# A change to a kernel

A Trainium2 kernel in raw Bass. Each change is traced through the code before it is run; then its result is given, and at the end why.

## The inputs

The reference program's inputs, by name, type and shape:

~~~text
x: float32 [8, 256, 128]
ctx_1024: float32 [8, 256, 128]
mask_BxS2_ik0: int32 [8, 256]
mask_BxSxS2_fk1: float32 [8, 256, 256]
L0_attn_Wq: float32 [128, 128]
L0_attn_Wk: float32 [128, 128]
L0_attn_Wv: float32 [128, 128]
L0_attn_Wo: float32 [128, 128]
L0_xattn_Wq: float32 [128, 128]
L0_xattn_bq: float32 [128]
L0_xattn_Wk: float32 [128, 128]
L0_xattn_bk: float32 [128]
L0_xattn_Wv: float32 [128, 128]
L0_xattn_bv: float32 [128]
L0_xattn_Wo: float32 [128, 128]
L0_xattn_bo: float32 [128]
L0_ffn_w_gate: float32 [512, 128]
L0_ffn_w_up: float32 [512, 128]
L0_ffn_w_down: float32 [128, 512]
L1_attn_norm_w: float32 [4, 128]
L1_attn_norm_b: float32 [4, 128]
L1_attn_in_proj_w: float32 [4, 128, 512]
L1_attn_conv_w: float32 [4, 256, 4]
L1_attn_conv_b: float32 [4, 256]
L1_attn_xproj_w: float32 [4, 256, 96]
L1_attn_dtproj_w: float32 [4, 64, 256]
L1_attn_dtproj_b: float32 [4, 256]
L1_attn_A_log: float32 [4, 256, 16]
L1_attn_skip_D: float32 [4, 256]
L1_attn_out_proj_w: float32 [4, 256, 128]
L1_attn_fn_w: float32 [128]
L1_attn_fn_b: float32 [128]
L1_xattn_w_q: float32 [16, 128, 64]
L1_xattn_w_k: float32 [16, 128, 64]
L1_xattn_w_v: float32 [16, 128, 64]
L1_xattn_w_o: float32 [16, 64, 128]
L1_ffn_router_w: float32 [8, 128]
L1_ffn_router_b: float32 [8]
L1_ffn_expert_w: float32 [8, 128, 128]
L1_ffn_expert_b: float32 [8, 128]
~~~

## The kernel

This version passes the check below. Parts that the changes do not touch are left out, as marked.

~~~python
from contextlib import ExitStack
import concourse.bass as bass
from concourse import mybir
ALU = mybir.AluOpType
ACT = mybir.ActivationFunctionType
AX = mybir.AxisListType
F32 = mybir.dt.float32
BF16 = mybir.dt.bfloat16
I32 = mybir.dt.int32
ds = bass.ds
P = 128
B = 8
L = 256
T = B * L
NT = T // P
CH = 512
HALF = 1024
HB = HALF // L
NH = 16
# ... lines 20 to 27 left out
NE = 8
# ... lines 29 to 34 left out
    def sb(self, name, shape, dt=F32):
        return self.ctx.enter_context(self.nc.sbuf_tensor(name, shape, dt))
# ... lines 37 to 47 left out
    def sb(self, name, shape, dt=F32):
        return self.ctx.enter_context(self.nc.sbuf_tensor(f"{self.name}_{name}", shape, dt))
# ... lines 50 to 91 left out
def load_stage(c, g):
    nc = c.nc
    with Stage(c, "load") as s:
# ... lines 95 to 108 left out
        turned = s.sem("turned")
        copied_act, copied_dve = s.sem("copied_act"), s.sem("copied_dve")
        sums, mean_done, step, ternary = s.sem("sums"), s.sem("mean_done"), s.sem("step"), s.sem("ternary")
# ... lines 112 to 227 left out
def norm_stage(c, name, src, dst, gain=None, bias=None, add_to=None):
    nc = c.nc
    with Stage(c, name) as s:
# ... lines 231 to 233 left out
        centred, squared, var_done, lnv_done, rstd_done, scaled, done = c.norm_sems
        base = 4 * c.norms
        c.norms += 1
        with nc.Block() as block:
# ... lines 238 to 247 left out
            def _(act):
# ... lines 249 to 251 left out
                for h in range(4):
                    act.wait_ge(var_done, base + h + 1)
                    act.activation(lnv[:, h * CH:(h + 1) * CH], c.ps[:, 4 + h, :], ACT.Ln,
                                   bias=c.eps[:, 0:1]).then_inc(lnv_done, 1)
                for h in range(4):
                    act.wait_ge(lnv_done, base + h + 1)
                    act.activation(rstd[:, h * CH:(h + 1) * CH], lnv[:, h * CH:(h + 1) * CH], ACT.Exp,
                                   scale=-0.5).then_inc(rstd_done, 1)
# ... lines 260 to 272 left out
def linear_attention_stage(c):
    nc = c.nc
    D = P // NH
    RS = 8
    GRP = 4
    NG = NH // GRP
    def head(n):
        return 4 * (n % 4) + n // 4
    with Stage(c, "la") as s:
# ... lines 282 to 292 left out
        mine = s.sb("mine", [P, NH])
# ... lines 294 to 307 left out
        with nc.Block() as block:
# ... lines 309 to 327 left out
            def _(pe):
                def project(b, p, first):
                    pe.wait_ge(x_in, b + 1)
                    if not first:
                        pe.wait_ge(feat, b)
                        pe.wait_ge(v_done, b)
                    for k in range(2):
                        mm = pe.matmul(c.ps[:, 6, k * L:(k + 1) * L], c.wqk[:, k, :], xb[:, p, :], start=True, stop=True)
                    mm.then_inc(proj, 1)
                    for t in range(2):
                        mm = pe.matmul(c.ps[:, 7, t * P:(t + 1) * P], xb[:, p, t * P:(t + 1) * P], c.wvo[:, 0, :],
                                       start=True, stop=True)
                    mm.then_inc(v_proj, 1)
# ... lines 341 to 346 left out
                def score(b, p, n, first):
                    h = head(n)
                    bank = c.ps[:, n % 2, :]
                    pe.wait_ge(qm_done, b * NH + n + 1)
                    if n >= 2 or not first:
                        pe.wait_ge(sc_done, b * NH + n - 1)
                    pe.matmul(bank[:, 0:L], qk[:, p, 1, 0:P], qm[:, p, h, :], start=True, stop=True)
                    pe.matmul(bank[:, L:L + P], qk[:, p, 1, P:L], qm[:, p, h, P:L],
                              start=True, stop=True).then_inc(scores, 1)
                def weigh(b, p, g, fresh):
                    if g == 0:
                        pe.wait_ge(v_done, b + 1)
                        if not fresh:
                            pe.wait_ge(scaled, b - 1)
                    pe.wait_ge(sc_done, b * NH + (g + 1) * GRP)
                    for kt in range(2):
                        for n in range(g * GRP, (g + 1) * GRP):
                            h = head(n)
                            i, a = h // 4, h % 4
                            mm = pe.matmul(c.ps[32 * i:32 * i + 32, 2 + p, kt * P:L], v[:, p, kt, i, 32 * a:32 * a + 32],
                                           sc[:, n % RS, 0:L] if kt == 0 else sc[:, n % RS, L:L + P],
                                           start=(g == 0 and kt == 0), stop=(g == NG - 1 and kt == 1),
                                           skip_group_check=True)
                    mm.then_inc(pv, 1)
                def out_projection(b, fresh):
                    pe.wait_ge(on_done, b)
                    if not fresh:
                        pe.wait_ge(x_done, b - 1)
                    pe.matmul(c.ps[:, 5, 0:L], c.wvo[:, 1, :], on[:, :], start=True, stop=True).then_inc(out_done, 1)
                pe.wait_ge(made, 11)
                project(0, 0, True)
                denominator(0, True)
                def body(b, p, fresh, first, last):
                    for n in range(NH):
                        score(b, p, n, first)
                        if n == 1 and not first:
                            weigh(b - 1, 1 - p, NG - 1, True)
                        if n == 3 and not last:
                            project(b + 1, 1 - p, False)
                        if n == 6 and not first:
                            out_projection(b, fresh)
                        if n > GRP and n % GRP == 1:
                            weigh(b, p, n // GRP - 1, fresh)
                        if n == 12 and not last:
                            denominator(b + 1, False)
                looped(pe, body)
                weigh(B - 1, 1, NG - 1, True)
                out_projection(B, False)
            @block.scalar
            def _(act):
                def copy_x(b, p, fresh):
                    if not fresh:
                        act.wait_ge(v_proj, b - 1)
                    act.activation(xb[:, p, :], c.xn[:, ds(b * L, L)], ACT.Copy).then_inc(x_in, 1)
                def prepare(b, p, fresh):
                    act.wait_ge(low_done, b + 1)
                    act.activation(low[:, :], low[:, :], ACT.Exp).then_inc(exp_done, 1)
                    act.wait_ge(v_proj, b + 1)
                    if not fresh:
                        act.wait_ge(pv, b * NG - NG)
                    act.activation(v[:, p, :, :, :].rearrange("p t i (a c) -> p (t i) a c", c=40)[:, :, :, 0:D],
                                   c.ps[:, 7, 0:L].rearrange("p (i a d) -> p i a d", a=4, d=D), ACT.Copy).then_inc(v_done, 1)
                    act.wait_ge(feat, b + 1)
                    if not fresh:
                        act.wait_ge(scores, b * NH - NH)
                    for n in range(NH):
                        h = head(n)
                        act.activation(qm[:, p, h, :], qk[:, p, 0, :], ACT.Copy, scale=mine[:, h:h + 1]).then_inc(qm_done, 1)
# ... lines 415 to 422 left out
                with act.Fori(1, B // 2 - 1) as i:
# ... lines 424 to 426 left out
                prepare(B - 1, 1, False)
            @block.vector
            def _(dve):
# ... lines 430 to 432 left out
                def features(b, p):
                    dve.wait_ge(exp_done, b + 1)
# ... lines 435 to 437 left out
                    dve.tensor_tensor_scan(cum[:, :], ones[:, :], qk[:, p, 1, :], 0.0, ALU.mult, ALU.add).then_inc(cum_done, 1)
                    dve.wait_ge(cum_done, b + 1)
                    dve.tensor_tensor(qc[:, :], qk[:, p, 0, :], cum[:, :], ALU.mult).then_inc(qc_done, 1)
                def invert(b, p):
                    dve.wait_ge(den_done, b + 1)
                    dve.reciprocal(rec[:, p, :], c.ps[:, 4, 0:L]).then_inc(rec_done, 1)
                def keep_causal(b, n, first):
                    dve.wait_ge(scores, b * NH + n + 1)
                    if n >= RS or not first:
                        dve.wait_ge(pv, b * NG + (n - RS) // GRP + 1)
                    dve.tensor_tensor(sc[:, n % RS, :], c.ps[:, n % 2, 0:3 * P], tri[:, :, :].rearrange("p a q -> p (a q)"),
                                      ALU.mult).then_inc(sc_done, 1)
                def divide(b, p):
                    dve.wait_ge(pv, b * NG + NG)
                    dve.wait_ge(rec_done, b + 1)
                    dve.tensor_tensor(on[:, :], c.ps[:, 2 + p, 0:L], rec[:, p, :], ALU.mult).then_inc(scaled, 1)
                    dve.wait_ge(scaled, b + 1)
                    dve.tensor_scalar(on[:, :], on[:, :], 1e-12, None, ALU.add).then_inc(on_done, 1)
                def finish(b):
                    dve.wait_ge(out_done, b + 1)
                    dve.tensor_tensor(c.xT[:, ds(b * L, L)], c.xT[:, ds(b * L, L)], c.ps[:, 5, 0:L],
                                      ALU.add).then_inc(x_done, 1)
# ... lines 460 to 462 left out
                invert(0, 0)
                def body(b, p, fresh, first, last):
                    for n in range(NH):
                        keep_causal(b, n, first)
                        if n == 2 and not first:
                            divide(b - 1, 1 - p)
                        if n == 4 and not last:
                            negative_part(b + 1)
                        if n == 7 and not first:
                            finish(b - 1)
                        if n == 8 and not last:
                            features(b + 1, 1 - p)
                        if n == 13 and not last:
                            invert(b + 1, 1 - p)
                looped(dve, body)
                divide(B - 1, 1)
                finish(B - 1)
def cross_attention_stage(c, name, D, masked_rows, weights):
    nc = c.nc
    small = not masked_rows
    W = NH * D
    OG = W // P
    QB = max(1, OG // 2)
    NQK = 2 * QB
    NV = max(1, 2 * W // CH)
    NP = NQK + NV
    GRP = 4 if small else 2
    NG = NH // GRP
# ... lines 491 to 507 stand in the diff
        pr = s.sb("pr", [P, RP, 2, L])
# ... lines 509 to 540 stand in the diff
                def _(sp):
                    for w, src in zip((wq, wk, wv), weights[0:3]):
                        sp.dma_start(w[:, :].rearrange("e (n d) -> e n d", d=D),
                                     src.rearrange("n e d -> e n d")).then_inc(w_in, 16)
                    sp.dma_start(wo[:, :].rearrange("p (g e) -> p g e", e=P),
                                 weights[3].rearrange("(g a) d e -> (a d) g e", a=2)).then_inc(w_in, 16)
                    sp.dma_start(m[:, :, :], c.mask1.rearrange("b (t p) k -> p (b t) k", p=P)).then_inc(mask_in, 16)
            @block.gpsimd
            def _(pool):
                if small:
                    pool.memset(v[:, :, :, :], 0.0).then_inc(consts, 1)
                    pool.memset(mine[:, :], 1.0).then_inc(consts, 1)
                    pool.wait_ge(consts, 2)
                    pool.affine_select(out=mine[:, :], in_=mine[:, :], compare_op=ALU.is_ge, fill=0.0, base=0,
                                       pattern=[[-D, NH]], channel_multiplier=1).then_inc(consts, 1)
                    pool.wait_ge(consts, 3)
                    pool.affine_select(out=mine[:, :], in_=mine[:, :], compare_op=ALU.is_ge, fill=0.0, base=D - 1,
# ... lines 558 to 564 stand in the diff
                        pool.tensor_tensor(pr[:, r, :, :], pr[:, r, :, :],
                                           rec[:, r, :].unsqueeze(2).broadcast_to([P, 2, L]), ALU.mult).then_inc(pr_done, 1)
                looped(pool, body)
            @block.tensor
# ... lines 569 to 580 stand in the diff
                            gr = 2 * (n % QB) + j
                            mm = pe.matmul(bank[:, j * L:(j + 1) * L], w[:, gr * P:(gr + 1) * P],
                                           src[:, ds(b * L, L)], start=True, stop=True)
                    else:
                        if n == NQK:
                            pe.wait_ge(ctx_in, b + 1)
                        if small:
                            for t in range(2):
                                mm = pe.matmul(bank[:, t * P:(t + 1) * P], cb[:, t * P:(t + 1) * P], wv,
                                               start=True, stop=True)
                        else:
                            t, half = divmod(n - NQK, 2)
# ... lines 593 to 599 stand in the diff
                    if n >= 2 or not first:
                        pe.wait_ge(exp_done if small else s_free, b * NH + n - 1)
                    h = head(n)
# ... lines 603 to 617 stand in the diff
                    if n >= 2 or not first:
                        pe.wait_ge(pT_done, b * NH + n - 1)
                    for kt in range(2):
                        for t in range(2):
# ... lines 622 to 635 stand in the diff
                    for kt in range(2):
                        for n in range(g * GRP, (g + 1) * GRP):
# ... lines 638 to 679 stand in the diff
                    eng.wait_ge(pv, b * NG + (n - RT) // GRP + 1)
                src = c.ps[:, 2 + n % 2, :]
                dst = pT[:, n % RT, :, :].rearrange("p t q -> p (t q)")
                if small:
                    eng.tensor_copy(dst, src).then_inc(pT_done, 1)
                else:
# ... lines 686 to 753 stand in the diff
                    if n >= 2 or not first:
                        dve.wait_ge(exp_done, b * NH + n - 1)
                    if small:
                        dve.tensor_reduce(mx[:, n % 2, :], bank, AX.X, ALU.max, negate=True).then_inc(max_done, 1)
                        return
                    dve.tensor_tensor(sm[:, n % 2, :, :], bank, m[:, ds(b * 2, 2), :], ALU.mult).then_inc(s_free, 1)
                    dve.wait_ge(s_free, b * NH + n + 1)
                    dve.sem_inc(shifted, 1)
                    for t in range(2):
                        a = dve.tensor_tensor_reduce(sm[:, n % 2, t, :], sm[:, n % 2, t, :], neg[:, t, :], -1.0, 3.0e38,
                                                     ALU.add, ALU.min, accum_out=mx[:, n % 2, t:t + 1])
                    a.then_inc(max_done, 1)
                def invert(b, n, first):
                    dve.wait_ge(exp_done, b * NH + n + 1)
                    if n >= RP or not first:
                        dve.wait_ge(pr_done, b * NH + n - RP + 1)
                    dve.reciprocal(rec[:, n % RP, :], den[:, n % RP, :]).then_inc(rec_done, 1)
                def output_bank(b, u, first):
                    dve.wait_ge(pv, b * NG + (u + 1) * NG // NO)
                    if small:
                        dve.tensor_scalar(oT[:, 0, :], c.ps[:, O0, 0:L], c.bv[:, 0:1], c.present[:, ds(b, 1)],
                                          ALU.add, ALU.mult).then_inc(oT_done, 1)
                    else:
                        dve.tensor_copy(oT[:, 2 * u:2 * u + 2, :].rearrange("p g q -> p (g q)"),
                                        c.ps[:, O0 + u % 2, :]).then_inc(oT_done, 1)
                def finish(b):
                    dve.wait_ge(out_done, b)
                    cols = c.xT[:, ds(b * L - L, L)]
                    if small:
                        dve.scalar_tensor_tensor(out=cols, in0=c.ps[:, WO, 0:L], scalar=c.bo[:, 0:1], in1=cols,
                                                 op0=ALU.add, op1=ALU.add).then_inc(x_done, 1)
                    else:
                        dve.tensor_tensor(cols, cols, c.ps[:, WO, 0:L], ALU.add).then_inc(x_done, 1)
                if small:
# ... lines 788 to 818 stand in the diff
    TB = CH // P
    NB = NT // TB
    with Stage(c, "ffn") as s:
        top = s.sb("top", [P, NT])
        unit = s.sb("unit", [P, NT])
        inv = s.sb("inv", [P, NT])
        s_gate = s.sb("s_gate", [P, NT])
        s_up = s.sb("s_up", [P, NT])
        xr = s.sb("xr", [P, NT, P])
        xq = s.sb("xq", [P, NT, P], BF16)
        xqT = s.sb("xqT", [P, T], BF16)
        gate = s.sb("gate", [P, 2, F])
        hid = s.sb("hid", [P, 2, F])
        ht = s.sb("ht", [P, 2, 4])
        hr = s.sb("hr", [P, 2, F])
        hq = s.sb("hq", [P, 2, F], BF16)
        hqT = s.sb("hqT", [P, 2, 4, P], BF16)
        y = s.sb("y", [P, 2, P])
        less = s.sb("less", [P, 1])
        (turned, top_done, unit_done, xr_done, xq_done, xq_turned, xqT_done, gu, gate_done, hid_done, ht_top, ht_unit,
         ht_inv, hr_done, hq_done, hq_turned, hqT_done, down, y_done, y_turned, x_done, less_set) = (s.sem(n) for n in (
            "turned top_done unit_done xr_done xq_done xq_turned xqT_done gu gate_done hid_done ht_top ht_unit "
            "ht_inv hr_done hq_done hq_turned hqT_done down y_done y_turned x_done less_set").split())
        FIRST, LAST = 4, NT
        def looped(eng, step):
            for t in range(FIRST):
                step(t, t % 2, t)
            with eng.Fori(FIRST // 2, LAST // 2) as i:
# ... lines 847 to 850 left out
        def has(n, lag):
            return n >= lag and n - lag < NT
        with nc.Block() as block:
            @block.tensor
            def _(pe):
                for a in range(NB):
# ... lines 857 to 859 left out
                    mm.then_inc(turned, 1)
# ... lines 861 to 867 left out
                def step(t, p, n):
                    if has(n, 0):
                        if n >= 2:
                            pe.wait_ge(hid_done, t - 1)
                        pe.matmul(c.ps[:, p, :], xqT[:, ds(t * P, P)], c.wguT[:, 0:F], start=True, stop=True).then_inc(gu, 1)
                        pe.matmul(c.ps[:, 2 + p, :], xqT[:, ds(t * P, P)], c.wguT[:, F:2 * F],
# ... lines 874 to 881 left out
                    if has(n, 3):
                        pe.wait_ge(y_done, t - 2)
                        if n >= 4:
                            pe.wait_ge(x_done, t - 3)
# ... lines 886 to 895 left out
            def _(act):
                for a in range(NB):
                    act.wait_ge(xq_turned, a + 1)
                    act.activation(xqT[:, a * CH:(a + 1) * CH], c.psb(4 + a)[:, 0:CH], ACT.Copy).then_inc(xqT_done, 1)
                act.wait_ge(less_set, 1)
                def step(t, p, n):
                    if has(n, 1):
                        act.wait_ge(hr_done, t)
                        if n >= 3:
                            act.wait_ge(hq_turned, t - 2)
                        act.activation(hq[:, 1 - p, :], hr[:, 1 - p, :], ACT.Identity, bias=less[:, 0:1]).then_inc(hq_done, 1)
                    if has(n, 0):
                        act.wait_ge(gu, t * 2 + 1)
                        if n >= 2:
                            act.wait_ge(hid_done, t - 1)
                        act.activation(gate[:, p, :], c.ps[:, p, :], ACT.Silu, scale=s_gate[:, ds(t, 1)]).then_inc(gate_done, 1)
                    if has(n, 1):
                        act.wait_ge(hq_turned, t)
                        if n >= 3:
                            act.wait_ge(down, t - 2)
                        act.activation(hqT[:, 1 - p, :, :].rearrange("p k q -> p (k q)"), c.psb(4)[:, 0:F],
                                       ACT.Copy).then_inc(hqT_done, 1)
                    if has(n, 2):
                        act.wait_ge(down, t - 1)
                        if n >= 4:
                            act.wait_ge(y_turned, t - 3)
                        act.activation(y[:, p, :], c.ps[:, 5, 0:P], ACT.Copy, scale=ht[:, p, 3:4]).then_inc(y_done, 1)
                looped(act, step)
            @block.vector
            def _(dve):
                dve.memset(less[:, :], -ROUND).then_inc(less_set, 1)
                for a in range(NB):
                    dve.wait_ge(turned, a + 1)
# ... lines 929 to 931 left out
                dve.tensor_scalar(unit[:, :], top[:, :], 1e-5, 1.0 / 127.0, ALU.max, ALU.mult).then_inc(unit_done, 1)
                dve.wait_ge(unit_done, 1)
                dve.reciprocal(inv[:, :], unit[:, :]).then_inc(unit_done, 1)
                dve.tensor_scalar(s_gate[:, :], unit[:, :], c.wmean[:, 0:1], None, ALU.mult).then_inc(unit_done, 1)
                dve.tensor_scalar(s_up[:, :], unit[:, :], c.wmean[:, 1:2], None, ALU.mult).then_inc(unit_done, 1)
                dve.wait_ge(unit_done, 4)
                for a in range(NB):
                    tiles = slice(a * TB, (a + 1) * TB)
                    dve.tensor_tensor(xr[:, tiles, :], c.ps[:, a, :].rearrange("p (t d) -> p t d", t=TB),
                                      inv[:, tiles].unsqueeze(2).broadcast_to([P, TB, P]), ALU.mult).then_inc(xr_done, 1)
# ... lines 942 to 945 left out
                def step(t, p, n):
                    if has(n, 0):
                        dve.wait_ge(gate_done, t + 1)
                        dve.wait_ge(gu, t * 2 + 2)
                        dve.scalar_tensor_tensor(out=hid[:, p, :], in0=c.ps[:, 2 + p, :], scalar=s_up[:, ds(t, 1)],
                                                 in1=gate[:, p, :], op0=ALU.mult, op1=ALU.mult).then_inc(hid_done, 1)
                    if has(n, 3):
                        dve.wait_ge(y_turned, t - 2)
                        cols = c.xT[:, ds(t * P - 3 * P, P)]
                        dve.tensor_tensor(cols, cols, c.ps[:, 6, 0:P], ALU.add).then_inc(x_done, 1)
                    if has(n, 0):
# ... lines 957 to 959 left out
                        dve.tensor_scalar(ht[:, p, 1:2], ht[:, p, 0:1], 1e-5, 1.0 / 127.0, ALU.max, ALU.mult).then_inc(ht_unit, 1)
# ... lines 961 to 968 left out
                        dve.tensor_scalar(hr[:, p, :], hid[:, p, :], ht[:, p, 2:3], ROUND, ALU.mult, ALU.add).then_inc(hr_done, 1)
                looped(dve, step)
def mamba_stage(c, g):
# ... lines 972 to 975 left out
    with Stage(c, "ma") as s:
# ... lines 977 to 1014 left out
        def half(gt):
# ... lines 1016 to 1034 left out
        with nc.Block() as block:
# ... lines 1036 to 1195 left out
            def _(act):
                act.sem_inc(bs_done, BS0)
                with act.Fori(0, NBLK) as i:
# ... lines 1199 to 1201 left out
                    for h in range(4):
                        act.wait_ge(var_done, i * 4 + h + 1)
                        act.activation(rstd[:, h * CH:(h + 1) * CH], c.ps[:, h, :], ACT.Ln,
                                       bias=c.eps[:, 0:1]).then_inc(lnv_done, 1)
                    for h in range(4):
                        act.wait_ge(lnv_done, i * 4 + h + 1)
                        act.activation(rstd[:, h * CH:(h + 1) * CH], rstd[:, h * CH:(h + 1) * CH], ACT.Exp,
                                       scale=-0.5).then_inc(rstd_done, 1)
# ... lines 1210 to 1269 left out
            def _(dve):
# ... lines 1271 to 1274 left out
                with dve.Fori(0, NBLK) as i:
# ... lines 1276 to 1286 left out
                    for k in range(4):
                        gt, h = divmod(k, 2)
                        src = pair(h).rearrange("p (b l) -> p b l", l=L)
# ... lines 1290 to 1331 left out
def expert_stage(c):
    nc = c.nc
    xn = c.xn
    with Stage(c, "moe") as s:
        pr = s.sb("pr", [P, NT, NE])
# ... lines 1337 to 1339 left out
        before = s.sb("before", [P, NE, NE])
        rank = s.sb("rank", [P, NT, NE])
        pick = s.sb("pick", [P, NT, NE])
        pT = s.sb("pT", [NE, T])
# ... lines 1344 to 1346 left out
        consts, logits, step, exp_done, picked, turned, pT_done, spread, masked, used, acc = (s.sem(x) for x in (
# ... lines 1348 to 1352 left out
        with nc.Block() as block:
# ... lines 1354 to 1401 left out
            def _(dve):
# ... lines 1403 to 1417 left out
                mine = pr[:, :, :].unsqueeze(3).broadcast_to([P, NT, NE, NE])
# ... lines 1419 to 1444 left out
def store_stage(c, g):
    nc = c.nc
    with Stage(c, "store") as s:
        o = s.sb("o", [P, NT, P])
        turned, copied, stored = s.sem("turned"), s.sem("copied"), s.sem("stored")
# ... lines 1450 to 1469 left out
def decoder_kernel(nc, g):
    with ExitStack() as ctx:
        c = Chip(nc, ctx)
        c.ps = ctx.enter_context(nc.psum_tensor("ps", [P, 8, CH], F32))
# ... lines 1474 to 1477 left out
        c.norm_sems = [ctx.enter_context(nc.semaphore(f"norm_{n}")) for n in ("centred", "squared", "var_done", "lnv_done", "rstd_done",
# ... lines 1479 to 1496 left out
            c.maskrow = c.sb("maskrow", [P, B, L], BF16)
# ... lines 1498 to 1557 left out
~~~

## The check

Each version is built for the chip and then run in the instruction-level simulator with its race detector on. The run must end, and the outputs must be finite and agree with the reference within bounds. A version can fail by a data race, a semaphore race, a deadlock, NaN or inf, wrong values, a read of memory that it has not written, or a refusal by the build. The simulator fills memory that was never written with NaN and refuses most reads of bytes that still belong to an earlier tile.

## Change 1, to the kernel above

~~~diff
--- before.py
+++ after.py
@@ -491,17 +491,17 @@
     NO = 1 if small else 4
     RP, RT = 8, 8
     LAG = 4
-    STEPS = NH + LAG + 2
+    FIRST_UNIT = NH // 2
     SCALE = float(D) ** -0.5
     O0 = 4
-    WO = 5 if small else 4
+    WO = 5 if small else 7
     if small:
         wq, wk, wv, wo = weights
     def head(n):
         return 4 * (n % 4) + n // 4 if small else n
     with Stage(c, name) as s:
         cb = s.sb("cb", [P, L])
-        q = s.sb("q", [P, OG, L])
+        q = s.sb("q", [P, 2, OG, L])
         mx = s.sb("mx", [P, 2, 2])
         den = s.sb("den", [P, RP, 2])
         rec = s.sb("rec", [P, RP, 2])
@@ -509,32 +509,45 @@
         pT = s.sb("pT", [P, RT, 2, L])
         oT = s.sb("oT", [P, OG, L])
         if masked_rows:
-            k = s.sb("k", [P, NH, L])
-            v = s.sb("v", [P, 2, W])
+            k = s.sb("k", [P, 2, NH, L])
+            v = s.sb("v", [P, 2, 2, W])
             m = s.sb("m", [P, NT, L])
             neg = s.sb("neg", [P, 2, L])
             sm = s.sb("sm", [P, 2, 2, L])
             wq, wk, wv = (s.sb(x, [P, W]) for x in ("wq", "wk", "wv"))
             wo = s.sb("wo", [P, W])
         else:
-            k = s.sb("k", [P, L])
-            v = s.sb("v", [P, 2, 4, 160])
-            mr = s.sb("mr", [1, L], BF16)
-            km = s.sb("km", [P, NH, L])
+            k = s.sb("k", [P, 2, L])
+            v = s.sb("v", [P, 2, 2, 4, 160])
+            mr = s.sb("mr", [1, 2, L], BF16)
+            km = s.sb("km", [P, 2, NH, L])
             mine = s.sb("mine", [P, NH])
         (w_in, mask_in, consts, ctx_in, proj, evac, neg_done, km_done, scores, s_free, shifted, max_done,
          exp_done, rec_done, pr_done, turned, pT_done, pv, oT_done, out_done, x_done) = (s.sem(n) for n in (
             "w_in mask_in consts ctx_in proj evac neg_done km_done scores s_free shifted max_done exp_done "
             "rec_done pr_done turned pT_done pv oT_done out_done x_done").split())
         def looped(eng, body):
-            body(0, True, False)
-            with eng.Fori(1, B - 1) as b:
-                body(b, False, False)
-            body(B - 1, False, True)
-        def qk_units(n):
-            return range(NQK)[(n - NH) * 4:(n - NH + 1) * 4] if n >= NH else range(0)
-        def v_units(n):
-            return range(NQK, NP)[(n - 1) * 2:n * 2] if n in (1, 2) else range(0)
+            body(0, 0, True, True, False)
+            body(1, 1, True, False, False)
+            with eng.Fori(1, B // 2 - 1) as i:
+                body(i * 2, 0, False, False, False)
+                body(i * 2 + 1, 1, False, False, False)
+            body(B - 2, 0, False, False, False)
+            body(B - 1, 1, False, False, True)
+        def units(n):
+            a = n - FIRST_UNIT
+            return range(min(NP, a * 3 // 2), min(NP, (a + 1) * 3 // 2)) if a >= 0 else range(0)
+        def late(n, lag, b, p, first):
+            if n >= lag:
+                return [(n - lag, b, p, first)] if n - lag < NH else []
+            return [] if first else [(n - lag + NH, b - 1, 1 - p, False)]
+        def groups(n, b, p, first):
+            done = n - LAG
+            if done <= 0:
+                if first or done % GRP or done + NH <= 0:
+                    return []
+                return [((done + NH) // GRP - 1, b - 1, 1 - p, False)]
+            return [(done // GRP - 1, b, p, first)] if done % GRP == 0 and done <= NH else []
         with nc.Block() as block:
             if masked_rows:
                 @block.sync
@@ -558,7 +571,7 @@
                                        pattern=[[D, NH]], channel_multiplier=-1).then_inc(consts, 1)
                 else:
                     pool.memset(k[:, :, :], 0.0).then_inc(consts, 1)
-                def body(b, first, last):
+                def body(b, p, fresh, first, last):
                     for n in range(NH):
                         pool.wait_ge(rec_done, b * NH + n + 1)
                         r = n % RP
@@ -569,12 +582,14 @@
             def _(pe):
                 if masked_rows:
                     pe.wait_ge(w_in, 64)
-                def project(b, n, first):
+                def project(b, n, first, second):
                     bank = c.ps[:, 6 + n % 2, :]
                     if n >= 2:
                         pe.wait_ge(evac, b * NP + n - 1)
                     elif not first:
                         pe.wait_ge(evac, b * NP)
+                    if 6 + n == WO and not first and not second:
+                        pe.wait_ge(x_done, b - 1)
                     if n < NQK:
                         w, src = (wq, c.xn) if n < QB else (wk, c.cT)
                         for j in range(min(2, OG)):
@@ -593,7 +608,7 @@
                             mm = pe.matmul(bank, cb[:, t * P:(t + 1) * P], wv[:, half * CH:(half + 1) * CH],
                                            start=True, stop=True)
                     mm.then_inc(proj, 1)
-                def score(b, n, first):
+                def score(b, p, n, first):
                     bank = c.ps[:, n % 2, :]
                     if n == 0:
                         pe.wait_ge(evac, b * NP + NQK)
@@ -603,15 +618,15 @@
                     if small:
                         pe.wait_ge(km_done, b * NH + n + 1)
                         pe.matmul(bank.rearrange("p (t k) -> p t k", t=2), c.ones_row[0:1, :],
-                                  mr[:, :].unsqueeze(1).broadcast_to([1, 2, L]), start=True, stop=False,
+                                  mr[:, p, :].unsqueeze(1).broadcast_to([1, 2, L]), start=True, stop=False,
                                   skip_group_check=True)
                     for t in range(2):
                         if small:
-                            mm = pe.matmul(bank[:, t * L:(t + 1) * L], q[:, 0, t * P:(t + 1) * P], km[:, h, :],
+                            mm = pe.matmul(bank[:, t * L:(t + 1) * L], q[:, p, 0, t * P:(t + 1) * P], km[:, p, h, :],
                                            start=False, stop=True, skip_group_check=True)
                         else:
-                            mm = pe.matmul(bank[:, t * L:(t + 1) * L], q[:, h // 2, t * P:(t + 1) * P],
-                                           k[:, h, :], start=True, stop=True)
+                            mm = pe.matmul(bank[:, t * L:(t + 1) * L], q[:, p, h // 2, t * P:(t + 1) * P],
+                                           k[:, p, h, :], start=True, stop=True)
                     mm.then_inc(scores, 1)
                 def turn(b, n, first):
                     pe.wait_ge(pr_done, b * NH + n + 1)
@@ -622,14 +637,11 @@
                             mm = pe.transpose(c.ps[:, 2 + n % 2, kt * L + t * P:kt * L + (t + 1) * P],
                                               pr[:, n % RP, t, kt * P:(kt + 1) * P], c.ident[:, :])
                     mm.then_inc(turned, 1)
-                def weigh(b, g, first):
+                def weigh(b, p, g, first):
                     if g == 0:
                         pe.wait_ge(evac, b * NP + NP)
-                        if not first:
-                            if small:
-                                pe.wait_ge(oT_done, b)
-                            else:
-                                pe.wait_ge(x_done, b)
+                        if small and not first:
+                            pe.wait_ge(oT_done, b)
                     if not small and g % 2 == 0 and (g >= 4 or not first):
                         pe.wait_ge(oT_done, b * NO + g // 2 - 1)
                     pe.wait_ge(pT_done, b * NH + (g + 1) * GRP)
@@ -638,42 +650,46 @@
                             h = head(n)
                             if small:
                                 i, a = h // 4, h % 4
-                                mm = pe.matmul(c.ps[32 * i:32 * i + 32, O0, 0:L], v[:, kt, i, 32 * a:32 * a + 32],
+                                mm = pe.matmul(c.ps[32 * i:32 * i + 32, O0, 0:L], v[:, p, kt, i, 32 * a:32 * a + 32],
                                                pT[:, n % RT, kt, :], start=(g == 0 and kt == 0),
                                                stop=(g == NG - 1 and kt == 1), skip_group_check=True)
                             else:
                                 r = h % 2
                                 at = (h // 2 % 2) * L
                                 mm = pe.matmul(c.ps[64 * r:64 * r + 64, O0 + h // 4 % 2, at:at + L],
-                                               v[:, kt, h * D:(h + 1) * D], pT[:, n % RT, kt, :],
+                                               v[:, p, kt, h * D:(h + 1) * D], pT[:, n % RT, kt, :],
                                                start=(kt == 0), stop=(kt == 1))
                     mm.then_inc(pv, 1)
-                def out_projection(b):
+                def out_projection(b, fresh, last):
                     pe.wait_ge(oT_done, b * NO)
+                    if not fresh:
+                        pe.wait_ge(x_done, b - 1)
+                    if not small and not last:
+                        pe.wait_ge(evac, b * NP + NP)
                     for gr in range(OG):
                         mm = pe.matmul(c.ps[:, WO, 0:L], wo[:, gr * P:(gr + 1) * P], oT[:, gr, :],
                                        start=(gr == 0), stop=(gr == OG - 1))
                     mm.then_inc(out_done, 1)
-                for n in range(NQK):
-                    project(0, n, True)
-                def body(b, first, last):
-                    for n in range(STEPS):
-                        if n < NH:
-                            score(b, n, first)
+                for n in range(NP):
+                    project(0, n, True, False)
+                def step(b, p, n, first):
+                    for a, b_, p_, f in late(n, LAG, b, p, first):
+                        turn(b_, a, f)
+                    for g, b_, p_, f in groups(n, b, p, first):
+                        weigh(b_, p_, g, f)
+                def body(b, p, fresh, first, last):
+                    for n in range(NH):
+                        score(b, p, n, first)
                         if not last:
-                            for a in qk_units(n):
-                                project(b + 1, a, False)
-                        for a in v_units(n):
-                            project(b, a, first)
-                        if n == LAG and not first:
-                            out_projection(b)
-                        if LAG <= n < NH + LAG:
-                            turn(b, n - LAG, first)
-                        done = n - LAG
-                        if done > 0 and done % GRP == 0 and done <= NH:
-                            weigh(b, done // GRP - 1, first)
+                            for a in units(n):
+                                project(b + 1, a, False, first)
+                        if n == LAG + 3 and not first:
+                            out_projection(b, fresh, False)
+                        step(b, p, n, first)
                 looped(pe, body)
-                out_projection(B)
+                for n in range(NH, NH + LAG + 1):
+                    step(B - 1, 1, n, False)
+                out_projection(B, False, True)
             def evacuate_turned(eng, b, n, first):
                 eng.wait_ge(turned, b * NH + n + 1)
                 if n >= RT or not first:
@@ -686,68 +702,70 @@
                     eng.activation(dst, src, ACT.Copy).then_inc(pT_done, 1)
             @block.scalar
             def _(act):
-                def evacuate(b, n, first):
+                def evacuate(b, p, n, first, second):
                     act.wait_ge(proj, b * NP + n + 1)
                     bank = c.ps[:, 6 + n % 2, :]
                     if n < NQK:
                         scale = SCALE if n < QB else 1.0
+                        if n == 0 and not first and not second:
+                            act.wait_ge(pv, b * NG - NG)
                         if small:
                             if n == 1:
-                                act.activation(mr[:, :], c.maskrow[0:1, ds(b, 1), :].rearrange("p a k -> p (a k)"), ACT.Copy)
-                            act.activation(q[:, 0, :] if n < QB else k[:, :], bank[:, 0:L], ACT.Identity, scale=scale,
+                                act.activation(mr[:, p, :], c.maskrow[0:1, ds(b, 1), :].rearrange("p a k -> p (a k)"), ACT.Copy)
+                            act.activation(q[:, p, 0, :] if n < QB else k[:, p, :], bank[:, 0:L], ACT.Identity, scale=scale,
                                            bias=c.bqk[:, n:n + 1]).then_inc(evac, 1)
                         else:
                             gr = 2 * (n % QB)
                             if n < QB:
-                                a = act.activation(q[:, gr:gr + 2, :].rearrange("p j l -> p (j l)"), bank,
+                                a = act.activation(q[:, p, gr:gr + 2, :].rearrange("p j l -> p (j l)"), bank,
                                                    ACT.Copy, scale=scale)
                             for r in range(2) if n >= QB else ():
                                 row = slice(64 * r, 64 * r + 64)
-                                a = act.activation(k[row, 2 * gr:2 * gr + 4, :].rearrange("p (j r) l -> p j r l", r=2)[:, :, r, :],
+                                a = act.activation(k[row, p, 2 * gr:2 * gr + 4, :].rearrange("p (j r) l -> p j r l", r=2)[:, :, r, :],
                                                    bank[row, :].rearrange("p (j l) -> p j l", j=2), ACT.Copy)
                             a.then_inc(evac, 1)
                         return
-                    if n == NQK and not first:
-                        act.wait_ge(pv, b * NG)
                     if small:
-                        act.activation(v[:, :, :, :].rearrange("p t i (a c) -> p (t i) a c", c=40)[:, :, :, 0:D],
+                        act.activation(v[:, p, :, :, :].rearrange("p t i (a c) -> p (t i) a c", c=40)[:, :, :, 0:D],
                                        bank[:, 0:L].rearrange("p (i a d) -> p i a d", a=4, d=D),
                                        ACT.Copy).then_inc(evac, 1)
                     else:
                         t, half = divmod(n - NQK, 2)
-                        act.activation(v[:, t, half * CH:(half + 1) * CH], bank, ACT.Copy).then_inc(evac, 1)
+                        act.activation(v[:, p, t, half * CH:(half + 1) * CH], bank, ACT.Copy).then_inc(evac, 1)
                 act.activation(cb[:, :], c.cT[:, 0:L], ACT.Copy).then_inc(ctx_in, 1)
                 act.wait_ge(consts, 4 if small else 1)
-                for n in range(NQK):
-                    evacuate(0, n, True)
-                def body(b, first, last):
-                    for n in range(STEPS):
+                for n in range(NP):
+                    evacuate(0, 0, n, True, False)
+                def step(b, p, n, first):
+                    if masked_rows:
+                        for a, b_, p_, f in late(n, LAG, b, p, first):
+                            evacuate_turned(act, b_, a, f)
+                def body(b, p, fresh, first, last):
+                    for n in range(NH):
                         if not last:
-                            for a in qk_units(n):
-                                evacuate(b + 1, a, False)
-                        for a in v_units(n):
-                            evacuate(b, a, first)
-                        if masked_rows and LAG <= n < NH + LAG:
-                            evacuate_turned(act, b, n - LAG, first)
-                        if n < NH:
-                            if n >= RP or not first:
-                                act.wait_ge(turned, b * NH + n - RP + 1)
-                            act.wait_ge(max_done, b * NH + n + 1)
-                            for t in range(2):
-                                src = sm[:, n % 2, t, :] if masked_rows else c.ps[:, n % 2, t * L:(t + 1) * L]
-                                a = act.activation(pr[:, n % RP, t, :], src, ACT.Exp, bias=mx[:, n % 2, t:t + 1],
-                                                   scale=-1.0 if masked_rows else 1.0,
-                                                   accum_out=den[:, n % RP, t:t + 1])
-                            a.then_inc(exp_done, 1)
+                            for a in units(n):
+                                evacuate(b + 1, 1 - p, a, False, first)
+                        step(b, p, n, first)
+                        if n >= RP or not first:
+                            act.wait_ge(turned, b * NH + n - RP + 1)
+                        act.wait_ge(max_done, b * NH + n + 1)
+                        for t in range(2):
+                            src = sm[:, n % 2, t, :] if masked_rows else c.ps[:, n % 2, t * L:(t + 1) * L]
+                            a = act.activation(pr[:, n % RP, t, :], src, ACT.Exp, bias=mx[:, n % 2, t:t + 1],
+                                               scale=-1.0 if masked_rows else 1.0,
+                                               accum_out=den[:, n % RP, t:t + 1])
+                        a.then_inc(exp_done, 1)
                         if n == 4 and not last:
                             act.wait_ge(proj, b * NP + NP)
                             act.activation(cb[:, :], c.cT[:, ds(b * L + L, L)], ACT.Copy).then_inc(ctx_in, 1)
                 looped(act, body)
+                for n in range(NH, NH + LAG):
+                    step(B - 1, 1, n, False)
             @block.vector
             def _(dve):
-                def keys_of_head(b, n):
+                def keys_of_head(b, p, n):
                     h = head(n)
-                    dve.tensor_scalar(km[:, h, :], k[:, :], mine[:, h:h + 1], None, ALU.mult).then_inc(km_done, 1)
+                    dve.tensor_scalar(km[:, p, h, :], k[:, p, :], mine[:, h:h + 1], None, ALU.mult).then_inc(km_done, 1)
                 def maximum(b, n, first):
                     dve.wait_ge(scores, b * NH + n + 1)
                     bank = c.ps[:, n % 2, :].rearrange("p (t k) -> p t k", t=2)
@@ -788,31 +806,40 @@
                     dve.wait_ge(consts, 4)
                 else:
                     dve.wait_ge(mask_in, 16)
-                def body(b, first, last):
+                if small:
+                    dve.wait_ge(evac, NQK)
+                    for n in range(4):
+                        keys_of_head(0, 0, n)
+                def step(b, p, n, first):
+                    for a, b_, p_, f in late(n, 1, b, p, first):
+                        invert(b_, a, f)
                     if small:
-                        dve.wait_ge(evac, b * NP + NQK)
-                        for n in range(4):
-                            keys_of_head(b, n)
-                    else:
+                        for a, b_, p_, f in late(n, LAG, b, p, first):
+                            evacuate_turned(dve, b_, a, f)
+                    for g, b_, p_, f in groups(n - 1, b, p, first):
+                        if (g + 1) % (NG // NO) == 0:
+                            output_bank(b_, (g + 1) // (NG // NO) - 1, f)
+                def body(b, p, fresh, first, last):
+                    if masked_rows:
+                        if not first:
+                            dve.wait_ge(max_done, b * NH)
                         dve.tensor_scalar(neg[:, :, :], m[:, ds(b * 2, 2), :], 1.0, 1.0e8,
                                           ALU.subtract, ALU.mult).then_inc(neg_done, 1)
                         dve.wait_ge(neg_done, b + 1)
-                    for n in range(STEPS + 1):
+                    for n in range(NH):
                         if small and n + 4 < NH:
-                            keys_of_head(b, n + 4)
-                        if n < NH:
-                            maximum(b, n, first)
-                        if 1 <= n <= NH:
-                            invert(b, n - 1, first)
-                        if small and LAG <= n < NH + LAG:
-                            evacuate_turned(dve, b, n - LAG, first)
-                        if n == LAG and not first:
+                            keys_of_head(b, p, n + 4)
+                        elif small and not last:
+                            if n + 4 == NH:
+                                dve.wait_ge(evac, b * NP + NP + NQK)
+                            keys_of_head(b + 1, 1 - p, n + 4 - NH)
+                        maximum(b, n, first)
+                        step(b, p, n, first)
+                        if n == LAG + 4 and not first:
                             finish(b)
-                        if small and n == STEPS:
-                            output_bank(b, 0, first)
-                        elif not small and n > LAG + 4 and (n - LAG) % 4 == 1:
-                            output_bank(b, (n - LAG) // 4 - 1, first)
                 looped(dve, body)
+                for n in range(NH, NH + LAG + 2):
+                    step(B - 1, 1, n, False)
                 finish(B)
 def ffn_stage(c):
     nc = c.nc
~~~

### Trace

1. The hunks, in order.
- Constants: `STEPS` goes, `FIRST_UNIT = 8` comes, and `WO` moves from bank 4 to bank 7 in the masked variant. `q` gets two slots.
- Buffers: `k`, `v`, `mr`, `km` get two slots. `looped` becomes 0, 1, `Fori(1, 3)` in pairs, 6, 7. `units`, `late`, `groups` are new.
- Pool: new body signature.
- PE: `project` gets an `x_done` wait. `score` and `weigh` index slot `p`. `out_projection` gets `x_done` and `evac` waits. The tail of a batch moves into the next body.
- ACT: slots in `evacuate`, the `pv` wait moves to unit 0, and all NP units run one batch ahead.
- DVE: keys of the next batch from n=12, a `max_done` wait before `neg`, shifted `output_bank` and `finish`, and an epilogue.

2. Constants. With D=64: OG=8, NQK=8, NP=12, GRP=2, NG=8, NO=4. Small with W=128: OG=1, NQK=2, NP=3, GRP=4, NG=4, NO=1. `looped` gives b = 0, 1, 2..5, 6, 7 with p = b%2. Every batch runs once.

3. Does `units` cover every unit? Masked, n=8..15: {0},{1,2},{3},{4,5},{6},{7,8},{9},{10,11}, twelve in all. Small: {0},{1,2}, then empty. PE and ACT use the same function, so `proj` and `evac` counts agree.

4. Do `late` and `groups` drop or repeat work? Masked `groups`: n=0,2,4 give g=5,6,7 of b-1, and n=6,8,10,12,14 give g=0..4 of b. Small: n=0,4 give g=2,3 of b-1, and n=8,12 give g=0,1. The PE epilogue, n=16..20, turns heads 12..15 and weighs the last groups, g=7 (small g=3) at n=20. `late` is empty at n=20. The DVE epilogue, n=16..21, reaches `groups(20)`. Work carried from batch 0 passes `f=False`, but it is heads 12..15 and g>=5 (small g>=2), where first=True would take the same waits. Complete.

5. Is a slot of `q`, `k`, `v` overwritten while in use? `evacuate(b', ..)` waits at n=0 on `pv, b * NG - NG`, with b'=2 that is `pv` 8, all of batch 0. The last group of batch 0 is weighed in body(1) at n=4, and ACT asks at n=8 of body(1). PE matmuls complete in program order (the Trainium skill, "TensorE: Matmul & The Clock Gate"), so batch 0's scores are finished too. For b'=1 the slot is fresh. Small `k` is read by DVE, closed through `km_done`, `scores`, `pv`. `mr` is covered by the same wait.

6. `km`: `keys_of_head(b + 1, 1 - p, 0..3)` runs at n=12..15, after `wait_ge(evac, b * NP + NP + NQK)`. Units 0 and 1 of b+1 are evacuated at n=8 and 9, so ACT is not held by DVE's n=12. The slot's former readers are scores of b-1, and DVE has already waited on scores of b. `km_done` counts in head order: 4 in the prologue, then one per n, so `b * NH + n + 1` names the right head.

7. Does bank 7, shared by odd units and the output projection, collide? In body(b), n=7, `out_projection` waits `evac, b * NP + NP`, hence unit 11 of batch b is out. DVE `finish(b)` at n=8 reads bank 7 and brings `x_done` to b. `project(b + 1, 1)` at n=9 waits `x_done, (b+1) - 1` = b. Unit 0 in between uses bank 6. In body(0), `second=True` skips the wait, and no output projection has run. In body(1), `fresh` skips `x_done` 0. Ordered both ways; the final projection has bank 7's evacuations behind `weigh` g=0's wait for `b * NP + NP`.

8. Can that form a cycle? PE n=9 needs DVE n=8, which needs scores head 8 (PE n=8), exp of heads 6 and 7 (ACT n=6,7), and `out_done` b (PE n=7). PE n=7 needs `oT_done` b*NO, from DVE n=5 `groups(4)`, which needs PE's last group at n=4. ACT n=8 needs `proj` unit 0 from PE n=8. Every dependency points to an equal or earlier n with the producer ahead. No cycle appears.

9. `oT` has one copy. Masked `output_bank(b, 0)` waits `pv` b*8+2, raised by g=1 at PE n=8, after `out_projection` at n=7 read the old `oT`. Small waits `pv` b*4+4, raised in body(b+1) n=4, after the reading of batch b-1's output at body(b) n=7. Ordered.

10. Banks 4 and 5 with `x_done` gone from `weigh`: g=0 waits b*4-1 (u=2 of b-1, bank 4), g=2 waits b*4 (bank 5), g=4 waits b*4+1, g=6 waits b*4+2. DVE issues u=0,1 at n=9,13 and u=2,3 at n=1,5 of the next body. `weigh` at n=6,10,14 and the next n=2 therefore finds each in time. Small g=0 waits `oT_done` b, issued at n=5 against `weigh` at n=8.

11. Rings. `pT`, masked: batch b head 0 waits `pv` b*8-3, which includes g=4 of b-1, holding head 8 of the same slot. Small gives b*4-1, including g=2. `pr` waits `turned` for head n-8, turned at step n-4. `den` and `rec` follow through `rec_done` and `pr_done`.

12. `cb`: ACT at n=4 waits `proj` (b+1)*NP, all of batch b's value projections, already issued in body(b-1). `ctx_in` becomes b+2, which `project(b+1, NQK)` awaits. `neg`: DVE's wait `max_done, b * NH` covers the reads of batch b-1; batch 0 needs none.

13. Initialised bytes? `pool.memset(k[:, :, :], 0.0)` now indexes a 4-D tensor with three slices, and `v[:, :, :, :]` a 5-D one. Indexing is NumPy-like, so missing indices take whole axes and both slots are zeroed. The evacuation APs keep at most three free dims, and ACT may read PSUM.

14. Space, masked: q 16, k 32, v 16, pr 16, pT 16, oT 8, m 16, neg 2, sm 4, wq/wk/wv 12, wo 4, cb 1, about 143 KiB plus small tiles. The Trainium skill's "SBUF — State Buffer" leaves about 208 KiB. The persistent tensors' declarations are mostly left out, so the total cannot be formed; about 65 KiB remains for them, and the visible ones (`xT`, `xn`, `cT`) suggest far less.

15. Weighing: no fault on any traced schedule. The riskiest new access is bank 7's reuse for `WO`, closed by `pe.wait_ge(x_done, b - 1)` in `project` and `pe.wait_ge(evac, b * NP + NP)` in `out_projection`. Residual doubt lies in unseen SBUF totals. The forecast is a pass.

Verdict before the run: it passes the check (chance of passing: 85 in 100).

### Result

The version passed the check.

## Why change 1 passed

A near version failed with a data race:

~~~text
RaceCondition: Single-core race (core 0)
WRITE(x1_neg) without proper synchronization with prior op READ(x1_neg) which is DVE instruction #1695, but this WRITE is only synchronized with DVE instructions through #1694.
Prior Instruction I-10538 : DVE TENSOR_TENSOR_REDUCE_ADD_MIN out=[dt.float32@x1_sm_set+512:[[1024, 128], [1, 256]], dt.float32@x1_mx_set+2:[[4, 128], [1, 1]]] in=[dt.float32@x1_sm_set+512:[[1024, 128], [1, 256]], dt.float32@x1_neg_set:[[512, 128], [1, 256]], 300000000000000000000000000000000000000, -1] isa_opcode=174 verify=True op_name=TENSOR_TENSOR_REDUCE_ADD_MIN rd1_en=True subdim=0 shape=CustomDveShape.TTSS imm2=0.0 row=1 perf_max=0 stateful=False 
[cut]
~~~

From that version to this one:

~~~diff
--- before.py
+++ after.py
@@ -822,4 +822,6 @@
                 def body(b, p, fresh, first, last):
                     if masked_rows:
+                        if not first:
+                            dve.wait_ge(max_done, b * NH)
                         dve.tensor_scalar(neg[:, :, :], m[:, ds(b * 2, 2), :], 1.0, 1.0e8,
                                           ALU.subtract, ALU.mult).then_inc(neg_done, 1)
~~~

The change could most easily have broken the single-copy `neg`, which DVE rewrites at the start of each masked body.

Before the change, the body ran through `range(STEPS + 1)`. `invert(b, 15)` ran at n=16 and waited `exp_done`. ACT raises `exp_done` only after `act.wait_ge(max_done, b * NH + n + 1)`, so DVE had waited past head 15's reduce before the next `neg` write.

Now `late(n, 1, ...)` moves head 15's `invert` to n=0 of the next body, after that write. Of the waits left before it, the one that reaches furthest over the reduces, `exp_done` for head 14 in `invert(b, 14)`, covers them only up to head 14.

`dve.wait_ge(max_done, b * NH)` restores the order. Batches 0..b-1 raise `max_done` 16 times each, on the t=1 reduce. The t=0 reduce precedes it in DVE's strict FIFO.

The near version lacks only this guard and wait. Its message names the WRITE of `x1_neg` against I-10538, a reduce writing `x1_mx_set+2`, which is `mx[:, 1, 0:1]`: an odd head, t=0. The message gives no head number, but the waits above cover every reduce up to head 14, so the odd head left is head 15.

The deciding rule comes from the message: same-engine program order alone does not order this write after the read. For two Vector engine accesses to the same bytes, the Trainium skill shows a same-engine hazard only for read-after-write. Whether this write-after-read would harm a chip was not run.

The trace in hindsight. Step 12 decided it: it names `max_done, b * NH` as covering the reads of batch b-1, and batch 0 has no earlier reader. It does not say that moving head 15's `invert` made the wait necessary, and step 15 ranks bank 7 as riskiest instead. Step 13 leaned on indexing with fewer slices than dimensions, and step 14 guessed at left-out tensors beyond its 143 KiB. The pass settles that the build accepts both; it does not by itself show the chip's behaviour.

To carry over. When a software pipeline moves a late consumer into the next loop body, check which of its waits also guarded single-copy buffers rewritten at that body's start, even where reader and writer share the Vector engine.
